# A change to a kernel

A Trainium2 kernel in raw Bass. Each change is traced through the code before it is run; then its result is given, and at the end why.

## The inputs

The reference program's inputs, by name, type and shape:

~~~text
L0_attn_hidden_states: float32 [8, 256, 256]
L0_attn_Wq: float32 [2048, 256]
L0_attn_Wk: float32 [2048, 256]
L0_attn_Wv: float32 [2048, 256]
L0_attn_Wg: float32 [2048, 256]
L0_attn_Wo: float32 [256, 2048]
L0_attn_Ws1: float32 [16, 256]
L0_attn_Ws2: float32 [1024, 16]
L0_attn_bs2: float32 [1024]
L0_attn_g_norm_weight: float32 [128]
L0_ffn_gate_W_packed: int32 [2048, 128]
L0_ffn_gate_scales: float32 [2048, 8]
L0_ffn_up_W_packed: int32 [2048, 128]
L0_ffn_up_scales: float32 [2048, 8]
L0_ffn_down_W_packed: int32 [256, 1024]
L0_ffn_down_scales: float32 [256, 64]
~~~

## The kernel

This version passes the check below. Parts that the changes do not touch are left out, as marked.

~~~python
from contextlib import ExitStack
import numpy as np
import concourse.bass as bass
from concourse import mybir
F32 = mybir.dt.float32
F32R = mybir.dt.float32r
F16 = mybir.dt.float16
I32 = mybir.dt.int32
ALU = mybir.AluOpType
ACT = mybir.ActivationFunctionType
AX_X = mybir.AxisListType.X
P = 128
B, T, D = 8, 256, 256
H, DK, DV, M = 16, 128, 128, 64
RANK = 16
MLP = 2048
HP = H // 2
BP = B // 2
TOK = 2 * T
KT = D // P
NT = TOK // P
NF = MLP // HP
EPS = 1e-5
CLAMP = 32.0
SCALE = DK ** -0.5
GELU_A, GELU_C = 0.044715, 0.7978845608028654
STEPS = HP * BP
GROUP = 32
SLOT_K = 3 * GROUP
W_VG, W_QK, W_GU, W_OD = range(4)
def build(nc, x, w_qkvg, w_packed, w_scaled, w_slot, w_slot1, g_norm, rope_tab, out):
    with ExitStack() as ctx:
        def sb(name, shape, dt=F32):
            return ctx.enter_context(nc.sbuf_tensor(name, shape, dt))
        def sem(name):
            return ctx.enter_context(nc.semaphore(name))
        acc = sb("acc", [P, BP * NT, D])
# ... lines 38 to 42 left out
        wod = [sb(f"wod_{s}", [P, 4, D], F32R) for s in ("hi", "lo")]
# ... lines 44 to 54 left out
        ident = sb("ident", [P, P])
# ... lines 56 to 63 left out
        G = [sb(f"G{i}", [P, NT * 256]) for i in range(2)]
        th = [sb(f"th{i}", [P, 256]) for i in range(2)]
        At = [sb(f"At{i}", [P, 3, P]) for i in range(4)]
        Wt = [sb(f"Wt{i}", [P, 3, P]) for i in range(4)]
# ... lines 68 to 70 left out
        og = sb("og", [P, NT * 256])
        ogT = [[sb(f"ogT_{s}{h}", [P, TOK], F32R) for h in range(2)] for s in ("hi", "lo")]
        inter = [[sb(f"inter_{s}{e}", [P, TOK], F32R) for e in range(2)] for s in ("hi", "lo")]
# ... lines 74 to 77 left out
        rs = sb("rs", [P, 8])
        rs2 = sb("rs2", [P, 8])
        ms = sb("ms", [P, 8])
        msn = sb("msn", [P, 8])
        mse = sb("mse", [P, 8])
        rstd = sb("rstd", [P, 8])
        scal = sb("scal", [P, 8])
        mhalf = sb("mhalf", [P, 8])
        bns = sb("bns", [P, NT, 6])
        mv = sb("mv", [P, NT, 2])
        bank = [ctx.enter_context(nc.psum_tensor(f"bank{i}", [P, 512], F32)) for i in range(8)]
        pj = bank[0:4]
        sc = bank[4:6]
        rg = bank[6:8]
        x_in = [sem(f"x_in{i}") for i in range(BP)]
        raw_in, packed_in, scaled_in, ws2_in = sem("raw_in"), sem("packed_in"), sem("scaled_in"), sem("ws2_in")
        ws1_in, const_in, out_sent = sem("ws1_in"), sem("const_in"), sem("out_sent")
        A_full, S_full, W_full, E_full = sem("A_full"), sem("S_full"), sem("W_full"), sem("E_full")
        ok_full, K_full, pT_full, o_full, ogT_full, out_full = (
            sem("ok_full"), sem("K_full"), sem("pT_full"), sem("o_full"), sem("ogT_full"), sem("out_full"))
# ... lines 98 to 101 left out
        A_off, W_off, v_ready, gtanh, p_ready, osq_done = (
            sem("A_off"), sem("W_off"), sem("v_ready"), sem("gtanh"), sem("p_ready"), sem("osq_done"))
# ... lines 104 to 106 left out
        A_diag, W_diag, G_ready, okz_done, mx_done = (
            sem("A_diag"), sem("W_diag"), sem("G_ready"), sem("okz_done"), sem("mx_done"))
        rs_done, rs2_done, ms_done, msn_done, mse_done, scal_done = (
            sem("rs_done"), sem("rs2_done"), sem("ms_done"), sem("msn_done"),
            sem("mse_done"), sem("scal_done"))
        og_done, ogT_lo, acc_done, qe_ready = sem("og_done"), sem("ogT_lo"), sem("acc_done"), sem("qe_ready")
        ff_arg, ff_gelu, inter_done = sem("ff_arg"), sem("ff_gelu"), sem("inter_done")
        cos_done, sin_done, clip_done, scan_done, enz_ready = (
            sem("cos_done"), sem("sin_done"), sem("clip_done"), sem("scan_done"), sem("enz_ready"))
        code_step = sem("code_step")
        ws2_lo, h1_lo = sem("ws2_lo"), sem("h1_lo")
        bn_done, mv_done, var_done, xn_done, xl_done = (
            sem("bn_done"), sem("mv_done"), sem("var_done"), sem("xn_done"), sem("xl_done"))
        mlp_w, down_w = sem("mlp_w"), sem("down_w")
        roped, inter_lo, pow_done, w_lo = (
            sem("roped"), sem("inter_lo"), sem("pow_done"), sem("w_lo"))
        const_set, consts, ws1_lo, xpow_done = sem("const_set"), sem("consts"), sem("ws1_lo"), sem("xpow_done")
        x_rows = x.rearrange("b (n p) d -> p (b n) d", p=P)
        out_rows = out.rearrange("b (n p) d -> p (b n) d", p=P)
        raw_k = raw[:, :].rearrange("p (k n) -> p k n", k=KT)
        mlp_raw = raw[:, 0:1024].rearrange("p (k n) -> p k n", k=KT)
        od_raw = raw[:, 1024:2048]
        xn = [og[:, :].rearrange("p (n d) -> p n d", n=NT), G[1][:, :].rearrange("p (n d) -> p n d", n=NT),
              vS[1][:, :, :], og[:, :].rearrange("p (n d) -> p n d", n=NT)]
        ws1 = osq[:, 0:KT * P].rearrange("p (k n) -> p k n", k=KT)
        ws1_s = [ogT[s][0][:, 0:KT * P].rearrange("p (k n) -> p k n", k=KT) for s in range(2)]
        xhl = (xh, xl)
        def wait(eng, s, value):
            if not isinstance(value, int) or value > 0:
                eng.wait_ge(s, value)
        def tokens(bp, tile=None):
            return slice(bp * TOK, (bp + 1) * TOK) if tile is None else slice(
                bp * TOK + tile * P, bp * TOK + (tile + 1) * P)
        def each_stage(eng, stage):
            for hp in range(HP):
                for bp in range(BP):
                    stage(hp, bp, hp == bp == 0, hp == HP - 1 and bp == BP - 1)
        def three(pe, dst, stat, mov, start, stop):
            pe.matmul(dst, stat[0], mov[0], start=start, stop=False)
            pe.matmul(dst, stat[0], mov[1], start=False, stop=False)
            return pe.matmul(dst, stat[1], mov[0], start=False, stop=stop)
        block = ctx.enter_context(nc.Block())
        @block.sync
        def _(sp):
            for bp in range(BP):
                sp.dma_start(acc[:, bp * NT:(bp + 1) * NT, :],
                             x_rows[:, bp * NT:(bp + 1) * NT, :]).then_inc(x_in[bp], 16)
                if bp == 0:
                    sp.dma_start(ws1, w_slot1).then_inc(ws1_in, 16)
                    sp.dma_start(raw[:, :], w_qkvg[0]).then_inc(raw_in, 16)
                    sp.dma_start(ws2_raw[:, :], w_slot[0]).then_inc(ws2_in, 16)
                    sp.dma_start(rope[:, :, :], rope_tab).then_inc(const_in, 16)
                    sp.dma_start(gn[:, :], g_norm).then_inc(const_in, 16)
                if bp == 1:
                    sp.dma_start(packed[:, :], w_packed[0]).then_inc(packed_in, 16)
                    sp.dma_start(scaled[:, :], w_scaled[0]).then_inc(scaled_in, 16)
            for hp in range(HP - 1):
                sp.wait_ge(w_lo, 4 * hp + 4)
                sp.wait_ge(ws2_lo, 4 * hp + 4)
                sp.dma_start(ws2_raw[:, :], w_slot[hp + 1]).then_inc(ws2_in, 16)
                sp.dma_start(raw[:, :], w_qkvg[hp + 1]).then_inc(raw_in, 16)
                sp.dma_start(packed[:, :], w_packed[hp + 1]).then_inc(packed_in, 16)
                sp.dma_start(scaled[:, :], w_scaled[hp + 1]).then_inc(scaled_in, 16)
            for bp in range(BP):
                sp.wait_ge(acc_done, 2 * ((HP - 1) * BP + bp + 1))
                sp.dma_start(out_rows[:, bp * NT:(bp + 1) * NT, :],
                             acc[:, bp * NT:(bp + 1) * NT, :]).then_inc(out_sent, 16)
            sp.wait_ge(out_sent, 16 * BP)
        @block.tensor
        def _(pe):
            def project_vg(n, bp, hp, i, free):
                if i == 0:
                    wait(pe, w_lo, 4 * hp + W_VG + 1)
                if free:
                    pe.wait_ge(ff_gelu if i % 2 == 0 else inter_done, 2 * (n - 1) + i // 2 + 1)
                for k in range(KT):
                    mm = three(pe, pj[i][:, :], [a[:, k, tokens(bp, i)] for a in xhl],
                               [w[:, k, :] for w in wvg], k == 0, k == KT - 1)
                mm.then_inc(vg_full, 1)
            def project_qk(n, bp, hp, i):
                if i == 0:
                    wait(pe, w_lo, 4 * hp + W_QK + 1)
                pe.wait_ge(G_ready, 4 * n + i + 1)
                for k in range(KT):
                    mm = three(pe, pj[i][:, :], [w[:, k, i * P:(i + 1) * P] for w in wqk],
                               [a[:, k, tokens(bp)] for a in xhl], k == 0, k == KT - 1)
                mm.then_inc(qk_full, 1)
            def mlp_up(st, bp, hp, i):
                if i == 0:
                    wait(pe, w_lo, 4 * hp + W_GU + 1)
                pe.wait_ge(cos_done, 4 * st + i + 1)
                col = (i % 2 * 2 + i // 2) * P
                for k in range(KT):
                    mm = three(pe, pj[i][:, :], [w[:, k, col:col + P] for w in wgu],
                               [a[:, k, tokens(bp)] for a in xhl], k == 0, k == KT - 1)
                mm.then_inc(ffn_full, 1)
            def slot_scores(n, bp, hp):
                if bp == 0:
                    pe.wait_ge(ws2_lo, 4 * hp + 4)
                pe.matmul(sc[0][:, :] if n is not None else sc[1][:, :],
                          ws2[:, :], h1[:, bp, :], start=True, stop=True).then_inc(S_full, 1)
            def slot_transpose(dst, src):
                for i in range(NT):
                    mm = pe.transpose(dst[:, i * P:(i + 1) * P], src[:, i * P:(i + 1) * P], ident[:, :])
                mm.then_inc(E_full, 1)
            def scores(st, bp, i, hp):
                h, b = i // 2, i % 2
# ... lines 214 to 219 left out
                pe.matmul(dst[:, T:T + P], qkT[:, 2 * h + 1, t0 + P:t0 + T], qkT[:, 2 * h, t0 + P:t0 + T],
                          start=True, stop=True).then_inc(A_full, 1)
            def slot_reads(st):
                pe.wait_ge(A_off, 4 * st + 4)
                pe.wait_ge(J_ready, st + 1)
                for b in range(2):
# ... lines 226 to 229 left out
                                  start=True, stop=False)
                    for dst, a, m in halves:
                        mm = pe.matmul(dst[:, c + P:c + T], esJ[:, 2 * b + 1, m], a[:, 2, :], start=False, stop=True)
                mm.then_inc(ok_full, 1)
            def slot_rows(st):
                pe.wait_ge(okz_done, st + 1)
                dst = sc[1]
                for i in range(NT):
                    mm = pe.transpose(dst[:, i * P:(i + 1) * P], okz[:, i * P:(i + 1) * P], ident[:, :])
                mm.then_inc(K_full, 1)
            def slot_weights(st, bp, b):
                t0 = b * T
                pair = [(sc[h], slice(h * M, (h + 1) * M)) for h in range(2)]
                for dst, g in pair:
                    pe.matmul(dst[:, 0:T], esT[bp % 2][g, t0:t0 + P], qe[g, t0:t0 + T], start=True, stop=True)
                for dst, g in pair:
                    mm = pe.matmul(dst[:, T:T + P], esT[bp % 2][g, t0 + P:t0 + T], qe[g, t0 + P:t0 + T],
                                   start=True, stop=True)
                mm.then_inc(W_full, 2)
            def values(st, bp, b):
                pe.wait_ge(W_off, 4 * st + 2 * b + 2)
                for h in range(2):
                    w = Wt[2 * b + h]
                    v0 = vS[bp % 2][:, 2 * b, h * DV:(h + 1) * DV]
                    v1 = vS[bp % 2][:, 2 * b + 1, h * DV:(h + 1) * DV]
                    c = h * DV
                    pe.matmul(rg[b][:, c:c + DV], w[:, 0, :], v0, start=True, stop=True)
                    c += 256
                    pe.matmul(rg[b][:, c:c + DV], w[:, 1, :], v0, start=True, stop=False)
                    mm = pe.matmul(rg[b][:, c:c + DV], w[:, 2, :], v1, start=False, stop=True)
                mm.then_inc(o_full, 1)
            def gated_transpose(done):
                pe.wait_ge(og_done, 2 * done)
                for h in range(2):
                    for i in range(NT):
                        mm = pe.transpose(rg[h][:, i * P:(i + 1) * P],
                                          og[:, i * 256 + h * DV:i * 256 + (h + 1) * DV], ident[:, :])
                    mm.then_inc(ogT_full, 1)
            def outputs(done, b, hp, free_okz):
                if b == 0:
                    pe.wait_ge(ogT_hi, 2 * done)
                    pe.wait_ge(ogT_lo, 2 * done)
                    pe.wait_ge(inter_lo, 2 * done)
                    wait(pe, w_lo, 4 * hp + W_OD + 1)
                elif free_okz is not None:
                    pe.wait_ge(okz_done, free_okz)
                for tt in range(2):
                    cols = slice((2 * b + tt) * P, (2 * b + tt + 1) * P)
                    for s in range(4):
                        src = ogT if s < 2 else inter
                        mm = three(pe, rg[1 - b][:, tt * D:(tt + 1) * D],
                                   [src[u][s % 2][:, cols] for u in range(2)],
                                   [w[:, s, :] for w in wod], s == 0, s == 3)
                mm.then_inc(out_full, 1)
            def transpose_x(bp):
                pe.wait_ge(xn_done, bp + 1)
                for k in range(KT):
                    if bp == 1:
                        pe.wait_ge(xh_done, k + 1)
                        pe.wait_ge(xl_done, k + 1)
                    if bp == 2 and k == 0:
                        pe.wait_ge(h1_done, 4)
                        pe.wait_ge(h1_lo, 2)
                    if bp == 2 and k == 1:
                        pe.wait_ge(h1_done, 4)
                        pe.wait_ge(h1_lo, 2)
                    if bp == 3 and k == 0:
                        pe.wait_ge(okz_done, 1)
                    if bp == 3 and k == 1:
                        pe.wait_ge(J_ready, 2)
                    for i in range(NT):
                        mm = pe.transpose(rg[k][:, i * P:(i + 1) * P], xn[bp][:, i, k::KT], ident[:, :])
                    mm.then_inc(xT_full, 1)
            def slot_inner(bp, dst):
                pe.wait_ge(xl_done, KT * (bp + 1))
                pe.wait_ge(xh_done, KT * (bp + 1))
                for k in range(KT):
                    mm = three(pe, dst[:, :], [w[:, k, :] for w in ws1_s],
                               [a[:, k, tokens(bp)] for a in xhl], k == 0, k == KT - 1)
                mm.then_inc(h1_full, 1)
            pe.wait_ge(consts, 1)
            transpose_x(0)
# ... lines 312 to 327 left out
            def stage(hp, bp, first, last):
# ... lines 329 to 375 left out
                else:
                    pe.wait_ge(acc_done, 2 * st - 1)
                for i in range(NT):
                    mm = pe.transpose(rg[1][:, i * P:(i + 1) * P], sm[:, i * P:(i + 1) * P], ident[:, :])
                mm.then_inc(pT_full, 1)
                if not last:
                    project_qk(st + 1, nbp, nhp, 0)
                    project_qk(st + 1, nbp, nhp, 1)
                pe.wait_ge(qe_ready, st + 1)
                if not last:
                    pe.wait_ge(es_ready, st + 2)
                    slot_transpose(rg[1], esT[nbp % 2])
                    pe.wait_ge(clip_done, st + 2)
                slot_weights(st, bp, 0)
                if not last:
                    project_qk(st + 1, nbp, nhp, 2)
                if first:
                    transpose_x(3)
                pe.wait_ge(W_off, 4 * st + 2)
                slot_weights(st, bp, 1)
                if not last:
                    project_qk(st + 1, nbp, nhp, 3)
                pe.wait_ge(v_ready, 4 * st + 4)
                if first:
                    slot_inner(3, rg[1])
                else:
                    pe.wait_ge(acc_done, 2 * st)
                values(st, bp, 0)
                if first:
                    pe.wait_ge(h1_done, 8)
                    pe.wait_ge(h1_lo, 4)
                elif not last:
                    pe.wait_ge(J_ready, st + 2)
                values(st, bp, 1)
            each_stage(pe, stage)
            gated_transpose(STEPS)
            outputs(STEPS, 0, HP - 1, None)
            outputs(STEPS, 1, HP - 1, None)
        @block.scalar
        def _(act):
            def split_hi(hp, which):
                if which == W_VG:
                    wait(act, vg_full, 16 * hp)
                    act.wait_ge(raw_in, 16 * hp + 16)
                    dst, src = wvg[0][:, :, :], raw_k[:, :, 512:1024]
                elif which == W_QK:
                    wait(act, qk_full, 16 * hp)
                    act.wait_ge(raw_in, 16 * hp + 16)
                    dst, src = wqk[0][:, :, :], raw_k[:, :, 0:512]
                elif which == W_GU:
                    wait(act, ffn_full, 16 * hp)
                    act.wait_ge(mlp_w, 2 * hp + 2)
                    dst, src = wgu[0][:, :, :], mlp_raw
                else:
                    wait(act, out_full, 8 * hp)
                    act.wait_ge(out_w, hp + 1)
                    act.wait_ge(down_w, 2 * hp + 2)
                    dst, src = wod[0][:, :, :].rearrange("p s c -> p (s c)"), od_raw
                act.activation(dst, src, ACT.Copy).then_inc(w_hi, 1)
            def prepare_scales(hp):
                act.wait_ge(scaled_in, 16 * hp + 16)
                act.activation(scaled[:, 0:512], scaled[:, 0:512], ACT.Copy, scale=2.0 ** 14)
                act.activation(scaled[:, 512:768], scaled[:, 512:768], ACT.Copy, scale=2.0 ** 13).then_inc(scales_set, 1)
            def prepare_out(hp):
                act.wait_ge(w_lo, 4 * hp + W_QK + 1)
                act.activation(od_raw[:, 0:512], scaled[:, 768:1280], ACT.Copy, scale=gn[:, 0:1]).then_inc(out_w, 1)
            def split_slot(hp):
                wait(act, S_full, BP * hp)
                act.wait_ge(ws2_in, 16 * hp + 16)
                act.activation(ws2[:, :], ws2_raw[:, :], ACT.Copy).then_inc(ws2_hi, 1)
            def copy_v(n, par, i):
                act.wait_ge(vg_full, 4 * n + i + 1)
                if i == 0:
                    wait(act, o_full, 2 * (n - 1))
                act.activation(vS[par][:, i, :], pj[i][:, 0:256], ACT.Copy).then_inc(v_ready, 1)
                wait(act, G_ready, 4 * n + i - 1)
                act.activation(th[i % 2][:, :], pj[i][:, 256:512], ACT.Tanh, scale=0.5).then_inc(gtanh, 1)
            def swap_halves(n, i):
                act.wait_ge(qk_full, 4 * n + i + 1)
                wait(act, roped, 4 * n + i - 1)
                act.activation(xs[i % 2][0:64, :], pj[i][64:128, :], ACT.Copy)
                act.activation(xs[i % 2][64:128, :], pj[i][0:64, :], ACT.Copy).then_inc(swapped, 1)
            def slot_exp(n, par):
                act.wait_ge(clip_done, n + 1)
                act.activation(esT[par][:, :], esT[par][:, :], ACT.Exp).then_inc(es_ready, 1)
            def copy_J(n, src):
                act.wait_ge(E_full, n + 1)
                wait(act, ok_full, n)
                act.activation(esJ[:, :, :].rearrange("p n m -> p (n m)"), src, ACT.Copy).then_inc(J_ready, 1)
            def softmax_exp(st):
                act.wait_ge(mx_done, st + 1)
                wait(act, pT_full, st)
                wait(act, rs_done, st)
                src = sc[1]
                for g in range(8):
                    c = slice(g * M, (g + 1) * M)
                    ins = act.activation(sm[:, c], src[:, c], ACT.Exp, bias=mx[:, g:g + 1], accum_out=ssum[:, g:g + 1])
                ins.then_inc(p_ready, 1)
            def off_diagonal(diag, done, dst, st, i, scale):
                act.wait_ge(diag, 4 * st + i + 1)
                act.activation(dst[i][:, 1, :], sc[i % 2][:, P:2 * P], ACT.Copy,
                               scale=scale).then_inc(done, 1)
            def square_o(st, b):
                act.wait_ge(o_full, 2 * st + b + 1)
                wait(act, ms_done, 2 * st + b)
                act.activation(osq[:, :], rg[b][:, :], ACT.Square).then_inc(osq_done, 1)
            def gated_hi(done, h):
                act.wait_ge(ogT_full, 2 * (done - 1) + h + 1)
                wait(act, out_full, 2 * (done - 1))
                act.activation(ogT[0][h][:, :], rg[h][:, :], ACT.Copy).then_inc(ogT_hi, 1)
            def gate_square(st, e):
                act.wait_ge(ffn_full, 4 * st + 2 * e + 1)
                wait(act, inter_done, 2 * (st - 1) + e + 1)
                act.activation(ffa[e][:, :], pj[2 * e][:, :], ACT.Square,
                               scale=GELU_A ** 0.5).then_inc(ff_sq, 1)
            def gate_tanh(st, e):
                act.wait_ge(ff_arg, 2 * st + e + 1)
                act.activation(ffb[e][:, :], ffb[e][:, :], ACT.Tanh, scale=GELU_C).then_inc(ff_tanh, 1)
            def hidden_hi(st, e):
                act.wait_ge(inter_done, 2 * st + e + 1)
                wait(act, out_full, 2 * st)
                act.activation(inter[0][e][:, :], ffb[e][:, :], ACT.Copy).then_inc(inter_hi, 1)
            def x_hi(bp):
                for k in range(KT):
                    act.wait_ge(xT_full, KT * bp + k + 1)
                    act.activation(xh[:, k, tokens(bp)], rg[k][:, :], ACT.Copy).then_inc(xh_done, 1)
            def inner_copy(bp, src):
                act.wait_ge(h1_full, bp + 1)
                for g in range(2):
                    rows = slice(g * GROUP, g * GROUP + RANK)
                    act.activation(h1[rows, bp, :], src[rows, :], ACT.Copy).then_inc(h1_done, 1)
            act.wait_ge(ws1_in, 16)
            for k in range(KT):
                ins = act.activation(ws1_s[0][:, k, :], ws1[:, k, :], ACT.Copy)
            ins.then_inc(ws1_hi, 1)
            act.wait_ge(const_set, 4)
            split_hi(0, W_VG)
# ... lines 513 to 522 left out
            act.wait_ge(const_in, 32)
            act.activation(gn[:, :], gn[:, :], ACT.Copy, scale=0.5).then_inc(gn_half, 1)
            act.wait_ge(gn_half, 1)
            prepare_out(0)
            x_hi(1)
            swap_halves(0, 0)
            swap_halves(0, 1)
            copy_J(0, sc[0][:, :])
            split_hi(0, W_GU)
            swap_halves(0, 2)
            inner_copy(1, rg[0])
            swap_halves(0, 3)
            def stage(hp, bp, first, last):
                st = 4 * hp + bp
                npar = (bp + 1) % 2
                a_args = (A_diag, A_off, At, st)
                w_args = (W_diag, W_off, Wt, st)
                more = hp < HP - 1
                off_diagonal(*a_args, 0, SCALE)
                off_diagonal(*a_args, 1, SCALE)
                gate_square(st, 0)
                gate_tanh(st, 0)
                if bp == 1:
                    split_hi(hp, W_OD)
                if bp == 3 and more:
                    split_hi(hp + 1, W_VG)
                off_diagonal(*a_args, 2, SCALE)
                off_diagonal(*a_args, 3, SCALE)
                gate_square(st, 1)
# ... lines 552 to 556 left out
                    slot_exp(st + 1, npar)
                if first:
                    x_hi(2)
                if not last:
                    copy_v(st + 1, npar, 0)
                    copy_v(st + 1, npar, 1)
                if first:
                    inner_copy(2, rg[1])
                if bp == 3 and more:
                    split_hi(hp + 1, W_QK)
                    prepare_scales(hp + 1)
                    prepare_out(hp + 1)
                softmax_exp(st)
                if not last:
                    copy_v(st + 1, npar, 2)
                    copy_v(st + 1, npar, 3)
                hidden_hi(st, 0)
                hidden_hi(st, 1)
                if not last:
                    swap_halves(st + 1, 0)
                    swap_halves(st + 1, 1)
                    copy_J(st + 1, rg[1][:, :])
                off_diagonal(*w_args, 0, 1.0)
                off_diagonal(*w_args, 1, 1.0)
                if bp == 3 and more:
                    split_hi(hp + 1, W_GU)
                if bp == 2 and more:
                    split_slot(hp + 1)
                if not last:
                    swap_halves(st + 1, 2)
                if first:
                    x_hi(3)
                off_diagonal(*w_args, 2, 1.0)
                off_diagonal(*w_args, 3, 1.0)
                if not last:
                    swap_halves(st + 1, 3)
                if first:
                    inner_copy(3, rg[1])
                square_o(st, 0)
                square_o(st, 1)
            each_stage(act, stage)
            gated_hi(STEPS, 0)
            gated_hi(STEPS, 1)
        @block.vector
        def _(dve):
            cos = rope[:, 0, :].unsqueeze(1).to_broadcast([P, 2, T])
            sin = rope[:, 1, :].unsqueeze(1).to_broadcast([P, 2, T])
            def two(ap):
                return ap.rearrange("p (b t) -> p b t", b=2)
            def diagonal(full, done, dst, st, i, mask, used):
                dve.wait_ge(full, 4 * st + i + 1)
                wait(dve, *used)
                src = sc[i % 2][:, 0:3 * P].rearrange("p (n t) -> p n t", n=3)
                dve.tensor_tensor(dst[i][:, 0:3:2, :], src[:, 0:3:2, :], mask[:, :, :], ALU.mult).then_inc(done, 1)
            def sum_squares(st, b):
                dve.wait_ge(osq_done, 2 * st + b + 1)
                wait(dve, msn_done, st)
                dve.tensor_reduce(ms[:, 4 * b:4 * b + 4], osq[:, :].rearrange("p (g d) -> p g d", g=4),
                                  AX_X, ALU.add).then_inc(ms_done, 1)
            def norm_arg(done):
                dve.wait_ge(ms_done, 2 * done)
                dve.wait_ge(rs2_done, done)
                wait(dve, mse_done, done - 1)
                dve.tensor_tensor(msn[:, :], ms[:, :], rs2[:, :], ALU.mult).then_inc(msn_done, 1)
                dve.wait_ge(msn_done, done)
                wait(dve, pow_done, done - 1)
                dve.tensor_scalar(mse[:, :], msn[:, :], 1.0 / DV, EPS, ALU.mult, ALU.add).then_inc(mse_done, 1)
            def gate_scale(done):
                dve.wait_ge(pow_done, done)
                wait(dve, og_done, 2 * (done - 1))
                dve.tensor_tensor(scal[:, :], rstd[:, :], rs[:, :], ALU.mult).then_inc(scal_done, 1)
                dve.wait_ge(scal_done, done)
                wait(dve, ogT_full, 2 * (done - 1))
            def gate_o(par, b):
                for q in range(4):
                    c = slice((4 * b + q) * P, (4 * b + q + 1) * P)
                    ins = dve.scalar_tensor_tensor(
                        out=og[:, c], in0=rg[b][:, q * P:(q + 1) * P], scalar=scal[:, 4 * b + q:4 * b + q + 1],
                        in1=G[par][:, c], op0=ALU.mult, op1=ALU.mult)
                ins.then_inc(og_done, 1)
            def gated_lo(done, h):
                dve.wait_ge(ogT_hi, 2 * (done - 1) + h + 1)
                wait(dve, out_full, 2 * (done - 1))
                dve.tensor_tensor(ogT[1][h][:, :], rg[h][:, :], ogT[0][h][:, :].bitcast(F32),
                                  ALU.subtract).then_inc(ogT_lo, 1)
            def clip(n, par, src):
                dve.wait_ge(S_full, n + 1)
                wait(dve, W_full, 4 * (n - 1))
                wait(dve, scan_done, 2 * (n - 1))
                dve.tensor_scalar(esT[par][:, :], src, CLAMP, -CLAMP, ALU.min, ALU.max).then_inc(clip_done, 1)
# ... lines 647 to 659 left out
            def invert(n, par, b):
                dve.wait_ge(scan_done, 2 * n + b + 1)
                c = slice(b * T, (b + 1) * T)
                dve.reciprocal(enzT[par][:, c], enzT[par][:, c]).then_inc(enz_ready, 1)
            def softmax_in(st, par):
                dve.wait_ge(ok_full, st + 1)
                dve.wait_ge(enz_ready, 2 * st + 2)
                wait(dve, K_full, st)
                dve.tensor_tensor(okz[:, :], rg[0][:, :], enzT[par][:, :], ALU.mult).then_inc(okz_done, 1)
            def softmax_max(st):
                dve.wait_ge(K_full, st + 1)
                wait(dve, p_ready, st)
                dve.tensor_reduce(mx[:, :], sc[1][:, :].rearrange("p (g m) -> p g m", m=M),
                                  AX_X, ALU.max, negate=True).then_inc(mx_done, 1)
# ... lines 674 to 680 left out
            def add_share(done, bp, b):
                dve.wait_ge(out_full, 2 * (done - 1) + b + 1)
                wait(dve, acc_done, 2 * (done - 1) + b)
                a = acc[:, bp * NT + 2 * b:bp * NT + 2 * b + 2, :].rearrange("p n c -> p (n c)")
                dve.tensor_tensor(a, rg[1 - b][:, :], a, ALU.add).then_inc(acc_done, 1)
            def gate_arg(st, e):
                dve.wait_ge(ff_sq, 2 * st + e + 1)
                wait(dve, inter_lo, 2 * (st - 1) + e + 1)
                dve.scalar_tensor_tensor(out=ffb[e][:, :], in0=ffa[e][:, :], scalar=1.0, in1=pj[2 * e][:, :],
                                         op0=ALU.add, op1=ALU.mult).then_inc(ff_arg, 1)
            def gate_gelu(st, e):
                dve.wait_ge(ff_tanh, 2 * st + e + 1)
                dve.scalar_tensor_tensor(out=ffa[e][:, :], in0=ffb[e][:, :], scalar=1.0, in1=pj[2 * e][:, :],
                                         op0=ALU.add, op1=ALU.mult).then_inc(ff_gelu, 1)
            def hidden(st, e):
                dve.wait_ge(ff_gelu, 2 * st + e + 1)
                dve.wait_ge(ffn_full, 4 * st + 2 * e + 2)
                dve.tensor_tensor(ffb[e][:, :], pj[2 * e + 1][:, :], ffa[e][:, :], ALU.mult).then_inc(inter_done, 1)
            def slot_query(st, par):
                dve.wait_ge(pT_full, st + 1)
                wait(dve, W_full, 4 * st)
                dve.tensor_tensor(qe[:, :], rg[1][:, :], enzT[par][:, :], ALU.mult).then_inc(qe_ready, 1)
            def rope_cos(n, i):
                dve.wait_ge(swapped, 4 * n + i + 1)
                wait(dve, roped, 4 * n + i - 1)
                dve.tensor_tensor(two(ra[i % 2][:, :]), two(pj[i][:, :]), cos, ALU.mult).then_inc(cos_done, 1)
            def rope_sin(n, i):
                dve.tensor_tensor(two(xs[i % 2][:, :]), two(xs[i % 2][:, :]), sin, ALU.mult).then_inc(sin_done, 1)
            def decode(hp, part):
                if part == 0:
                    dve.wait_ge(packed_in, 16 * hp + 16)
                    ins = dve.tensor_scalar(packed[:, :], packed[:, :], 0xFF, None, ALU.bitwise_and)
                else:
                    dve.wait_ge(code_step, 5 * hp + part)
                if part == 1:
                    ins = dve.scalar_tensor_tensor(out=codes[:, :], in0=packed[:, :], scalar=12, in1=packed[:, :],
                                                   op0=ALU.logical_shift_left, op1=ALU.bitwise_or)
                if part == 2:
                    ins = dve.tensor_scalar(packed[:, :], codes[:, :], 9, 0x0E000E00, ALU.logical_shift_left,
                                            ALU.bitwise_and)
                if part == 3:
                    ins = dve.tensor_scalar(codes[:, :], codes[:, :], 12, -0x7FFF8000, ALU.logical_shift_left,
                                            ALU.bitwise_and)
                if part == 4:
                    ins = dve.tensor_tensor(packed[:, :], packed[:, :], codes[:, :], ALU.bitwise_or)
                ins.then_inc(code_step, 1)
# ... lines 727 to 744 left out
            def x_lo(bp):
                for k in range(KT):
                    dve.wait_ge(xh_done, KT * bp + k + 1)
                    dve.tensor_tensor(xl[:, k, tokens(bp)], rg[k][:, :], xh[:, k, tokens(bp)].bitcast(F32),
                                      ALU.subtract).then_inc(xl_done, 1)
            def slot_lo(hp):
                rows = slice(GROUP, 2 * GROUP)
                dve.wait_ge(ws2_hi, hp + 1)
                dve.tensor_tensor(ws2[rows, :], ws2_raw[rows, :], ws2[rows, :].bitcast(F32),
                                   ALU.subtract).then_inc(ws2_lo, 4)
            def inner_lo(bp, src):
                dve.wait_ge(h1_done, 2 * bp + 2)
                dve.tensor_tensor(h1[2 * GROUP:2 * GROUP + RANK, bp, :], src[0:RANK, :],
                                  h1[0:RANK, bp, :].bitcast(F32), ALU.subtract).then_inc(h1_lo, 1)
            normalise(0)
            x_lo(0)
# ... lines 761 to 773 left out
            x_lo(1)
            cumulate(0, 0)
            dve.wait_ge(const_in, 32)
            for i in range(4):
                rope_cos(0, i)
                rope_sin(0, i)
                if i == 2:
                    inner_lo(1, rg[0])
            def stage(hp, bp, first, last):
                st = 4 * hp + bp
                par, npar, pbp = bp % 2, (bp + 1) % 2, (bp - 1) % BP
                more = hp < HP - 1
                a_args = (A_full, A_diag, At, st)
                w_args = (W_full, W_diag, Wt, st)
                if bp == 3 and more:
                    slot_lo(hp + 1)
                diagonal(*a_args, 0, mask_a, (ok_full, st))
                if not first:
                    sum_squares(st - 1, 1)
                diagonal(*a_args, 1, mask_a, (ok_full, st))
                if first:
                    invert(0, 0, 0)
                else:
                    norm_arg(st)
                gate_arg(st, 0)
                if first:
# ... lines 800 to 863 left out
                if not last:
                    rope_cos(st + 1, 2)
                    rope_sin(st + 1, 2)
                    rope_cos(st + 1, 3)
                    rope_sin(st + 1, 3)
                if first:
                    inner_lo(3, rg[1])
                sum_squares(st, 0)
                if bp == 1 and more:
                    decode(hp + 1, 1)
                if bp == 2 and more:
                    decode(hp + 1, 3)
            each_stage(dve, stage)
            sum_squares(STEPS - 1, 1)
            norm_arg(STEPS)
            gate_scale(STEPS)
            gate_o((BP - 1) % 2, 0)
            gate_o((BP - 1) % 2, 1)
            gated_lo(STEPS, 0)
            gated_lo(STEPS, 1)
            add_share(STEPS, BP - 1, 0)
            add_share(STEPS, BP - 1, 1)
        @block.gpsimd
        def _(pool):
            def split_lo(hp, which):
                pool.wait_ge(w_hi, 4 * hp + which + 1)
                if which == W_VG:
                    dst, src, hi = wvg[1][:, :, :], raw_k[:, :, 512:1024], wvg[0][:, :, :]
                elif which == W_QK:
                    dst, src, hi = wqk[1][:, :, :], raw_k[:, :, 0:512], wqk[0][:, :, :]
                elif which == W_GU:
                    dst, src, hi = wgu[1][:, :, :], mlp_raw, wgu[0][:, :, :]
                else:
                    dst, src, hi = (wod[1][:, :, :].rearrange("p s c -> p (s c)"), od_raw,
                                    wod[0][:, :, :].rearrange("p s c -> p (s c)"))
                pool.tensor_tensor(dst, src, hi.bitcast(F32), ALU.subtract).then_inc(w_lo, 1)
            def dequantise(hp, which):
                halves = packed[:, :].bitcast(F16).rearrange("p (n two) -> p n two", two=2)
                pool.wait_ge(code_step, 5 * hp + 5)
                pool.wait_ge(scales_set, hp + 1)
                if which == W_GU:
                    pool.wait_ge(w_lo, 4 * hp + W_QK + 1)
                    for k in range(KT):
                        pool.tensor_tensor(mlp_raw[:, k, :], halves[:, 0:512, k], scaled[:, 0:512],
                                           ALU.mult).then_inc(mlp_w, 1)
                else:
                    for e in range(2):
                        pool.tensor_tensor(od_raw[:, 512 + e * D:512 + (e + 1) * D], halves[:, 512:768, e],
                                           scaled[:, 512:768], ALU.mult).then_inc(down_w, 1)
            def rotate(n, i):
                pool.wait_ge(cos_done, 4 * n + i + 1)
                pool.wait_ge(sin_done, 4 * n + i + 1)
                wait(pool, A_full, 4 * n)
                pool.tensor_tensor(qkT[:, i, :], ra[i % 2][:, :], xs[i % 2][:, :], ALU.add).then_inc(roped, 1)
            def norm_pow(done):
                pool.wait_ge(mse_done, done)
                wait(pool, scal_done, done - 1)
                pool.tensor_tensor(rstd[:, :], mse[:, :], mhalf[:, :], ALU.pow).then_inc(pow_done, 1)
            def hidden_lo(st, e):
                pool.wait_ge(inter_hi, 2 * st + e + 1)
                pool.tensor_tensor(inter[1][e][:, :], ffb[e][:, :], inter[0][e][:, :].bitcast(F32),
                                   ALU.subtract).then_inc(inter_lo, 1)
# ... lines 926 to 939 left out
            def x_pow(bp):
                pool.wait_ge(var_done, bp + 1)
                if bp:
                    pool.wait_ge(xn_done, bp)
                pool.tensor_tensor(rstd[:, 0:NT], mse[:, 0:NT], mhalf[:, 0:NT], ALU.pow).then_inc(xpow_done, 1)
# ... lines 945 to 955 left out
            rotate(0, 3)
            def stage(hp, bp, first, last):
                st = 4 * hp + bp
                more = hp < HP - 1
                if first:
                    x_pow(2)
                else:
                    norm_pow(st)
                if bp == 1:
                    dequantise(hp, W_OD)
                    split_lo(hp, W_OD)
                if bp == 3 and more:
                    split_lo(hp + 1, W_VG)
                    split_lo(hp + 1, W_QK)
                if first:
                    x_pow(3)
                if bp == 3 and more:
                    dequantise(hp + 1, W_GU)
                hidden_lo(st, 0)
                hidden_lo(st, 1)
                if not last:
                    for i in range(4):
                        rotate(st + 1, i)
                        if i == 1 and bp == 3 and more:
                            split_lo(hp + 1, W_GU)
            each_stage(pool, stage)
            norm_pow(STEPS)
def lay_out(a):
    c = np.ascontiguousarray
    def heads(w):
        return w.reshape(HP, 2, P, P, KT).transpose(0, 3, 4, 1, 2)
    q, k, v, g = (heads(a[f"L0_attn_{n}"]) for n in ("Wq", "Wk", "Wv", "Wg"))
    qk = np.stack([q, k], axis=4).reshape(HP, P, KT, 512)
    vg = np.stack([v, g], axis=3).reshape(HP, P, KT, 512)
    qkvg = np.concatenate([qk, vg], axis=3).reshape(HP, P, KT * 1024)
    def units(w):
        return w.reshape(HP, P, 2, w.shape[1]).transpose(0, 3, 2, 1).reshape(HP, w.shape[1], 2 * P)
    down = a["L0_ffn_down_W_packed"].reshape(D, HP, P).transpose(1, 2, 0)
    packed = np.concatenate([units(a["L0_ffn_gate_W_packed"]), units(a["L0_ffn_up_W_packed"]), down], axis=2)
    rep = P // (D // 32)
    gs, us = (np.repeat(units(a[f"L0_ffn_{n}_scales"]), rep, axis=1) for n in ("gate", "up"))
    ds = np.repeat(a["L0_ffn_down_scales"].reshape(D, HP, 8).transpose(1, 2, 0), rep, axis=1)
    wo = a["L0_attn_Wo"].reshape(D, HP, 2, P).transpose(1, 3, 2, 0).reshape(HP, P, 2 * D)
    scaled = np.concatenate([gs, us, ds, wo], axis=2)
    slot = np.zeros((HP, SLOT_K, P), a["L0_attn_Ws2"].dtype)
    slot1 = np.zeros((P, KT, P), a["L0_attn_Ws1"].dtype)
    for g in range(0, SLOT_K, GROUP):
        slot[:, g:g + RANK] = a["L0_attn_Ws2"].reshape(HP, P, RANK).transpose(0, 2, 1)
        slot[:, g + RANK] = a["L0_attn_bs2"].reshape(HP, P)
        slot1[:, :, g:g + RANK] = a["L0_attn_Ws1"].reshape(RANK, P, KT).transpose(1, 2, 0)
    return {"x": c(a["L0_attn_hidden_states"]), "w_qkvg": c(qkvg), "w_packed": c(packed), "w_scaled": c(scaled),
            "w_slot": c(slot), "w_slot1": slot1, "g_norm": c(a["L0_attn_g_norm_weight"].reshape(P, 1))}
def rope_table():
    pos = np.arange(T, dtype=np.float32)
    inv = (1.0 / np.power(np.float32(10000.0), np.arange(0, DK, 2, dtype=np.float32) / np.float32(DK))).astype(np.float32)
    ang = inv[:, None] * pos[None, :]
    cos, sin = np.cos(ang).astype(np.float32), np.sin(ang).astype(np.float32)
    return np.ascontiguousarray(np.stack([np.concatenate([cos, cos]), np.concatenate([-sin, sin])], axis=1))
def kernel(**inputs):
# ... lines 1015 to 1019 left out
    args = [nc.dram_tensor(f"in_{n}", a.shape, mybir.dt.from_np(a.dtype), kind="ExternalInput").ap()
            for n, a in arrays.items()]
    out = nc.dram_tensor("out_0", (B, T, D), F32, kind="ExternalOutput").ap()
# ... lines 1023 to 1026 left out
~~~

## The check

Each version is built for the chip and then run in the instruction-level simulator with its race detector on. The run must end, and the outputs must be finite and agree with the reference within bounds. A version can fail by a data race, a semaphore race, a deadlock, NaN or inf, wrong values, a read of memory that it has not written, or a refusal by the build. The simulator fills memory that was never written with NaN and refuses most reads of bytes that still belong to an earlier tile.

## Change 1, to the kernel above

~~~diff
--- before.py
+++ after.py
@@ -122,6 +122,7 @@
             sem("roped"), sem("inter_lo"), sem("pow_done"), sem("w_lo"))
         const_set, consts, ws1_lo, xpow_done = sem("const_set"), sem("consts"), sem("ws1_lo"), sem("xpow_done")
         x_rows = x.rearrange("b (n p) d -> p (b n) d", p=P)
+        last_hi, last_lo = sem("last_hi"), sem("last_lo")
         out_rows = out.rearrange("b (n p) d -> p (b n) d", p=P)
         raw_k = raw[:, :].rearrange("p (k n) -> p k n", k=KT)
         mlp_raw = raw[:, 0:1024].rearrange("p (k n) -> p k n", k=KT)
@@ -137,6 +138,12 @@
         def tokens(bp, tile=None):
             return slice(bp * TOK, (bp + 1) * TOK) if tile is None else slice(
                 bp * TOK + tile * P, bp * TOK + (tile + 1) * P)
+        def weight_bank(st, i):
+            return pj[i] if st == STEPS - 1 and i > 1 else sc[i % 2]
+        def score_bank(st, i):
+            return sc[i % 2]
+        def last_bank(b, h):
+            return (sc if b == 0 else rg)[h]
         def each_stage(eng, stage):
             for hp in range(HP):
                 for bp in range(BP):
@@ -167,11 +174,15 @@
                 sp.dma_start(raw[:, :], w_qkvg[hp + 1]).then_inc(raw_in, 16)
                 sp.dma_start(packed[:, :], w_packed[hp + 1]).then_inc(packed_in, 16)
                 sp.dma_start(scaled[:, :], w_scaled[hp + 1]).then_inc(scaled_in, 16)
-            for bp in range(BP):
+            for bp in range(BP - 1):
                 sp.wait_ge(acc_done, 2 * ((HP - 1) * BP + bp + 1))
                 sp.dma_start(out_rows[:, bp * NT:(bp + 1) * NT, :],
                              acc[:, bp * NT:(bp + 1) * NT, :]).then_inc(out_sent, 16)
-            sp.wait_ge(out_sent, 16 * BP)
+            for b in range(2):
+                rows = slice((BP - 1) * NT + 2 * b, (BP - 1) * NT + 2 * b + 2)
+                sp.wait_ge(acc_done, 2 * STEPS - 1 + b)
+                sp.dma_start(out_rows[:, rows, :], acc[:, rows, :]).then_inc(out_sent, 16)
+            sp.wait_ge(out_sent, 16 * (BP + 1))
         @block.tensor
         def _(pe):
             def project_vg(n, bp, hp, i, free):
@@ -239,7 +250,7 @@
                 mm.then_inc(K_full, 1)
             def slot_weights(st, bp, b):
                 t0 = b * T
-                pair = [(sc[h], slice(h * M, (h + 1) * M)) for h in range(2)]
+                pair = [(weight_bank(st, 2 * b + h), slice(h * M, (h + 1) * M)) for h in range(2)]
                 for dst, g in pair:
                     pe.matmul(dst[:, 0:T], esT[bp % 2][g, t0:t0 + P], qe[g, t0:t0 + T], start=True, stop=True)
                 for dst, g in pair:
@@ -281,6 +292,25 @@
                                    [src[u][s % 2][:, cols] for u in range(2)],
                                    [w[:, s, :] for w in wod], s == 0, s == 3)
                 mm.then_inc(out_full, 1)
+            def last_transpose(b):
+                pe.wait_ge(og_done, 2 * STEPS - 1 + b)
+                for h in range(2):
+                    for i in (2 * b, 2 * b + 1):
+                        mm = pe.transpose(last_bank(b, h)[:, i % 2 * P:(i % 2 + 1) * P],
+                                          og[:, i * 256 + h * DV:i * 256 + (h + 1) * DV], ident[:, :])
+                    mm.then_inc(ogT_full, 1)
+            def last_outputs(b, units):
+                for tt in range(2):
+                    cols = slice((2 * b + tt) * P, (2 * b + tt + 1) * P)
+                    for s in units:
+                        src = ogT if s < 2 else inter
+                        if tt == 0 and s < 2:
+                            pe.wait_ge(last_hi, 2 * b + s + 1)
+                            pe.wait_ge(last_lo, 2 * b + s + 1)
+                        mm = three(pe, pj[2 * b + tt][:, 0:D], [src[u][s % 2][:, cols] for u in range(2)],
+                                   [w[:, s, :] for w in wod], s == 2, s == 1)
+                    if s == 1:
+                        mm.then_inc(out_full, 1)
             def transpose_x(bp):
                 pe.wait_ge(xn_done, bp + 1)
                 for k in range(KT):
@@ -391,8 +421,14 @@
                     project_qk(st + 1, nbp, nhp, 2)
                 if first:
                     transpose_x(3)
-                pe.wait_ge(W_off, 4 * st + 2)
+                if last:
+                    pe.wait_ge(inter_done, 2 * STEPS)
+                else:
+                    pe.wait_ge(W_off, 4 * st + 2)
                 slot_weights(st, bp, 1)
+                if last:
+                    pe.wait_ge(inter_lo, 2 * STEPS)
+                    last_outputs(0, (2, 3))
                 if not last:
                     project_qk(st + 1, nbp, nhp, 3)
                 pe.wait_ge(v_ready, 4 * st + 4)
@@ -408,9 +444,10 @@
                     pe.wait_ge(J_ready, st + 2)
                 values(st, bp, 1)
             each_stage(pe, stage)
-            gated_transpose(STEPS)
-            outputs(STEPS, 0, HP - 1, None)
-            outputs(STEPS, 1, HP - 1, None)
+            last_outputs(1, (2, 3))
+            for b in range(2):
+                last_transpose(b)
+                last_outputs(b, (0, 1))
         @block.scalar
         def _(act):
             def split_hi(hp, which):
@@ -471,9 +508,9 @@
                     c = slice(g * M, (g + 1) * M)
                     ins = act.activation(sm[:, c], src[:, c], ACT.Exp, bias=mx[:, g:g + 1], accum_out=ssum[:, g:g + 1])
                 ins.then_inc(p_ready, 1)
-            def off_diagonal(diag, done, dst, st, i, scale):
+            def off_diagonal(diag, done, dst, st, bank_of, i, scale):
                 act.wait_ge(diag, 4 * st + i + 1)
-                act.activation(dst[i][:, 1, :], sc[i % 2][:, P:2 * P], ACT.Copy,
+                act.activation(dst[i][:, 1, :], bank_of(st, i)[:, P:2 * P], ACT.Copy,
                                scale=scale).then_inc(done, 1)
             def square_o(st, b):
                 act.wait_ge(o_full, 2 * st + b + 1)
@@ -535,8 +572,8 @@
             def stage(hp, bp, first, last):
                 st = 4 * hp + bp
                 npar = (bp + 1) % 2
-                a_args = (A_diag, A_off, At, st)
-                w_args = (W_diag, W_off, Wt, st)
+                a_args = (A_diag, A_off, At, st, score_bank)
+                w_args = (W_diag, W_off, Wt, st, weight_bank)
                 more = hp < HP - 1
                 off_diagonal(*a_args, 0, SCALE)
                 off_diagonal(*a_args, 1, SCALE)
@@ -566,12 +603,15 @@
                     split_hi(hp + 1, W_QK)
                     prepare_scales(hp + 1)
                     prepare_out(hp + 1)
+                if last:
+                    hidden_hi(st, 0)
+                    hidden_hi(st, 1)
                 softmax_exp(st)
                 if not last:
                     copy_v(st + 1, npar, 2)
                     copy_v(st + 1, npar, 3)
-                hidden_hi(st, 0)
-                hidden_hi(st, 1)
+                    hidden_hi(st, 0)
+                    hidden_hi(st, 1)
                 if not last:
                     swap_halves(st + 1, 0)
                     swap_halves(st + 1, 1)
@@ -595,18 +635,21 @@
                 square_o(st, 0)
                 square_o(st, 1)
             each_stage(act, stage)
-            gated_hi(STEPS, 0)
-            gated_hi(STEPS, 1)
+            for b in range(2):
+                for h in range(2):
+                    act.wait_ge(ogT_full, 2 * (STEPS - 1) + 2 * b + h + 1)
+                    act.activation(ogT[0][h][:, b * 256:(b + 1) * 256], last_bank(b, h)[:, 0:256],
+                                   ACT.Copy).then_inc(last_hi, 1)
         @block.vector
         def _(dve):
             cos = rope[:, 0, :].unsqueeze(1).to_broadcast([P, 2, T])
             sin = rope[:, 1, :].unsqueeze(1).to_broadcast([P, 2, T])
             def two(ap):
                 return ap.rearrange("p (b t) -> p b t", b=2)
-            def diagonal(full, done, dst, st, i, mask, used):
+            def diagonal(full, done, dst, st, bank_of, i, mask, used):
                 dve.wait_ge(full, 4 * st + i + 1)
                 wait(dve, *used)
-                src = sc[i % 2][:, 0:3 * P].rearrange("p (n t) -> p n t", n=3)
+                src = bank_of(st, i)[:, 0:3 * P].rearrange("p (n t) -> p n t", n=3)
                 dve.tensor_tensor(dst[i][:, 0:3:2, :], src[:, 0:3:2, :], mask[:, :, :], ALU.mult).then_inc(done, 1)
             def sum_squares(st, b):
                 dve.wait_ge(osq_done, 2 * st + b + 1)
@@ -783,8 +826,8 @@
                 st = 4 * hp + bp
                 par, npar, pbp = bp % 2, (bp + 1) % 2, (bp - 1) % BP
                 more = hp < HP - 1
-                a_args = (A_full, A_diag, At, st)
-                w_args = (W_full, W_diag, Wt, st)
+                a_args = (A_full, A_diag, At, st, score_bank)
+                w_args = (W_full, W_diag, Wt, st, weight_bank)
                 if bp == 3 and more:
                     slot_lo(hp + 1)
                 diagonal(*a_args, 0, mask_a, (ok_full, st))
@@ -873,16 +916,43 @@
                     decode(hp + 1, 1)
                 if bp == 2 and more:
                     decode(hp + 1, 3)
+            def last_gate(b):
+                c = slice(4 * b, 4 * b + 4)
+                dve.wait_ge(ms_done, 2 * STEPS - 1 + b)
+                if b == 0:
+                    dve.wait_ge(rs2_done, STEPS)
+                    dve.wait_ge(pow_done, STEPS - 1)
+                dve.tensor_tensor(msn[:, c], ms[:, c], rs2[:, c], ALU.mult).then_inc(msn_done, 1)
+                dve.wait_ge(msn_done, STEPS + b)
+                dve.tensor_scalar(mse[:, c], msn[:, c], 1.0 / DV, EPS, ALU.mult, ALU.add).then_inc(mse_done, 1)
+                if b == 0:
+                    sum_squares(STEPS - 1, 1)
+                dve.wait_ge(pow_done, STEPS + b)
+                if b == 0:
+                    dve.wait_ge(og_done, 2 * (STEPS - 1))
+                    dve.wait_ge(ogT_full, 2 * (STEPS - 1))
+                dve.tensor_tensor(scal[:, c], rstd[:, c], rs[:, c], ALU.mult).then_inc(scal_done, 1)
+                dve.wait_ge(scal_done, STEPS + b)
+                gate_o((BP - 1) % 2, b)
+            def last_gated_lo(b):
+                for h in range(2):
+                    dve.wait_ge(last_hi, 2 * b + h + 1)
+                    dve.tensor_tensor(ogT[1][h][:, b * 256:(b + 1) * 256], last_bank(b, h)[:, 0:256],
+                                      ogT[0][h][:, b * 256:(b + 1) * 256].bitcast(F32), ALU.subtract).then_inc(last_lo, 1)
+            def last_share(b):
+                for tt in range(2):
+                    i = 2 * b + tt
+                    dve.wait_ge(out_full, 2 * (STEPS - 1) + i + 1)
+                    a = acc[:, (BP - 1) * NT + i, :]
+                    ins = dve.tensor_tensor(a, pj[i][:, 0:D], a, ALU.add)
+                ins.then_inc(acc_done, 1)
             each_stage(dve, stage)
-            sum_squares(STEPS - 1, 1)
-            norm_arg(STEPS)
-            gate_scale(STEPS)
-            gate_o((BP - 1) % 2, 0)
-            gate_o((BP - 1) % 2, 1)
-            gated_lo(STEPS, 0)
-            gated_lo(STEPS, 1)
-            add_share(STEPS, BP - 1, 0)
-            add_share(STEPS, BP - 1, 1)
+            last_gate(0)
+            last_gate(1)
+            last_gated_lo(0)
+            last_gated_lo(1)
+            last_share(0)
+            last_share(1)
         @block.gpsimd
         def _(pool):
             def split_lo(hp, which):
@@ -979,7 +1049,12 @@
                         if i == 1 and bp == 3 and more:
                             split_lo(hp + 1, W_GU)
             each_stage(pool, stage)
-            norm_pow(STEPS)
+            for b in range(2):
+                c = slice(4 * b, 4 * b + 4)
+                pool.wait_ge(mse_done, STEPS + b)
+                if b == 0:
+                    pool.wait_ge(scal_done, STEPS - 1)
+                pool.tensor_tensor(rstd[:, c], mse[:, c], mhalf[:, c], ALU.pow).then_inc(pow_done, 1)
 def lay_out(a):
     c = np.ascontiguousarray
     def heads(w):
~~~

### Trace

1. Hunks, in order.
- Semaphores `last_hi`, `last_lo` are added.
- `weight_bank`, `score_bank`, `last_bank` are added: banks `sc`, and for step 31 `pj[2]`, `pj[3]`, plus `rg`.
- Sync: the last batch pair's store is split in two, on `acc_done` 63 and 64; `out_sent` total is 80.
- `slot_weights` takes its banks from `weight_bank`.
- `last_transpose` and `last_outputs` are new: `sc`, `rg`, `pj[0..3]`, `ogT_full`, `out_full`.
- PE stage: in the last step `W_off` is replaced by `inter_done` 64; then `inter_lo` 64 and `last_outputs(0,(2,3))`.
- PE tail is replaced.
- ScalarE: `off_diagonal` takes `bank_of`, the arg tuples grow, `hidden_hi` moves ahead of `softmax_exp` in the last step, and the tail is rewritten.
- VectorE: `diagonal` takes `bank_of`; `last_gate`, `last_gated_lo` and `last_share` replace the tail.
- GpSimd: the last `norm_pow` is split in column halves.

2. Numbers: STEPS = 32, the last st = 31. Before the tail, `og_done`, `ogT_full`, `out_full`, `acc_done` stand at 62 and `msn_done`, `mse_done`, `pow_done`, `scal_done` at 31.

3. Call shapes. The tuples now end in `score_bank` or `weight_bank`, so `diagonal(*a_args, 0, mask_a, (ok_full, st))` binds st, bank_of, i, mask, used. `off_diagonal(*w_args, 2, 1.0)` binds likewise. For st < 31 both functions give `sc[i % 2]`, as before. At st = 31, `weight_bank` gives `sc[0]`, `sc[1]` for i = 0, 1 and `pj[2]`, `pj[3]` for i = 2, 3. For the weight products, writer, VectorE reader and ScalarE reader all use the same function.

4. Does the second `slot_weights` overwrite live data in `pj[2]`, `pj[3]`? Their last readers are `gate_square(31,1)`, `gate_arg`, `gate_gelu(31,1)` on `pj[2]` and `hidden(31,1)` on `pj[3]`. `hidden` waits for `ff_gelu`, which descends from `ff_sq` through `ff_tanh`, and increments `inter_done` to 64. `pe.wait_ge(inter_done, 2 * STEPS)` covers every one. The dropped wait `W_off` 126 guarded `sc`, which this call no longer writes. The two row halves (partitions 0-63 and 64-127) go to separate banks, so the row-tile collision that the Trainium skill's PSUM page describes does not arise. Columns 0:384 are all written before VectorE reads 0:128 and 256:384.

5. `last_outputs(0,(2,3))` opens groups in `pj[0]`, `pj[1]`. Their last readers, `gate_gelu(31,0)` and `hidden(31,0)`, precede `inter_done` 64. `inter` is complete at `inter_lo` 64, since `hidden_lo` follows `inter_hi`. `wod` for hp = 7 was split at bp = 1 of that hp, and its low part is `w_lo` 32. `gated_transpose`/`outputs` for earlier steps run in omitted stage lines; `outputs` itself carries `w_lo, 4 * hp + W_OD + 1`, and hp is 7 for step 30's output. That wait is in hand.

6. Is the accumulation broken by splitting it? Flags are `s == 2` start and `s == 1` stop. Per bank the order is 2, 3, later 0, 1: one start. The PSUM page says a start clears bits over its own 2 KiB bank; each tile tt has its own bank `pj[2b+tt]`, and nothing else is started there in between. For `pj[2]`, `pj[3]` the start comes in `last_outputs(1,(2,3))`, after `values(31,3,1)` waited for `W_off` 128. That is ScalarE's read of `pj[3]`, itself after `W_diag` 128. Both readers are finished.

7. Could the earlier `hidden_hi` deadlock ScalarE? It now waits for `inter_done` 64 and `out_full` 62 ahead of `softmax_exp`, which gives `p_ready`. `gate_tanh(31,1)` is not in the printed lines after the gap, so it belongs to omitted lines 552-556, earlier on ScalarE. A cycle would need VectorE's `hidden(31,1)`, or PE's `outputs` with b = 1, to sit behind a wait for `p_ready`. Both positions are in the omitted stage lines and cannot be read. Printed hints: `outputs` b = 1 waits only for `okz_done`, the same event that precedes `slot_rows`, and it precedes the printed part that transposes `sm`. Nothing printed makes the cycle; the question stays as a residual risk.

8. `inter_lo` 64 wait on PE: GpSimd's `hidden_lo(31,·)` needs `inter_hi`, given before `softmax_exp` and therefore before PE's transposes of `sm`. GpSimd's preceding `norm_pow(31)` needs `mse_done` 31 from `norm_arg(31)`, early in VectorE's stage. No cycle here.

9. `last_gate(0)`. `ms_done` 63 comes from `sum_squares(31,0)`. `rs2_done` 32 and `pow_done` 31 cover the read of `rs2` and the reuse of `mse` and `msn` (GpSimd's power 31 followed `mse_done` 31). `msn_done` becomes 32 and is waited for; `mse_done` becomes 32. `sum_squares(31,1)` then waits for `osq_done` 64; `square_o(31,1)` waits for `ms_done` 63, already met, and writes `osq`. `ms[4:8]` is free since `msn_done` 31. GpSimd waits for `mse_done` 32 and `scal_done` 31, then gives `pow_done` 32. VectorE's `scal` reuse waits for `og_done` 62, and `og` reuse for `ogT_full` 62. `scal_done` 32 is waited for, then `gate_o` gives `og_done` 63.

10. `last_gate(1)`: `ms_done` 64, `msn_done` 33, `mse_done` 33, `pow_done` 33, `scal_done` 33, `og_done` 64. Columns 4:8 are disjoint from the first half. GpSimd's second trip overwrites `rstd[4:8]`, last read in scale 31, covered by its `scal_done` 31.

11. `last_transpose(0)` writes `sc` after `og_done` 63. Earlier readers of `sc` were weights 0 and 1, and `values(31,3,0)` waited for `W_off` 126. `last_transpose(1)` writes `rg` after `og_done` 64, which follows both `gate_o` reads; `square_o` was earlier by `osq_done`. `ogT_full` runs 63 to 66, which are ScalarE's four wait values.

12. ScalarE overwrites `ogT[0]` without an `out_full` wait of its own. `hidden_hi(31,0)` on the same engine waited for `out_full` 62, and PE's `outputs(31)` had waited for `ogT_lo` 62, so VectorE's read is also past. `last_gated_lo` follows `last_hi`, hence is covered transitively.

13. Tail order. PE's `last_outputs(0,(0,1))` needs `last_lo` 2; VectorE reaches `last_gated_lo(0)` after `last_gate(1)`, which needs nothing from PE beyond `values`. Then `last_transpose(1)`, `last_hi` 3 and 4, `last_lo` 3 and 4, and the outputs. `out_full` is 63, 64, 65, 66; `last_share` waits for 62 + i + 1. Every wait is reachable.

14. `last_share`: `acc[:, 12 + i, :]` and `pj[i][:, 0:256]` are both [128, 256]. Those rows were last written by share 28; `add_share(31)` waited for `acc_done` 61 on VectorE. `acc_done` 63 and 64 release rows 12-13 and 14-15 to the stores. Five stores give `out_sent` 80.

15. Weighing: every printed access is ordered and every count matches. The riskiest new access is the weight product in `pj[2]`, `pj[3]`, closed by `pe.wait_ge(inter_done, 2 * STEPS)`. The one alternative is a cycle around the moved `hidden_hi`, depending on unseen order. The forecast is a pass, with deadlock as the chief doubt.

Verdict before the run: it passes the check (chance of passing: 82 in 100).

### Result

The version passed the check. It also gave the right result on a Trainium2 chip.

## Why change 1 passed

A near version failed with a data race:

~~~text
PsumBankConflict: PSUM bank conflict (core 0): DVE READ(bank4) and the earlier Activation READ(bank4) both use PSUM bank 4, partitions 0-31, and nothing orders them: the earlier instruction is Activation instruction #1491 and engine DVE is only synchronized with Activation instructions through #1490.
Prior Instruction I-10434 : ACT Activation wait:S[ogT_full]>=64 out=[dt.float32r@ogT_hi1_set:[[512, 128], [1, 256]]] in=[dt.float32@bank4_set+256:[[512, 128], [1, 256]], 0, 1, 0] func=ActivationFunctionType.Copy  update:S[last_hi]++1
[cut]
~~~

From that version to this one:

~~~diff
--- before.py
+++ after.py
@@ -143,4 +143,6 @@
         def score_bank(st, i):
             return sc[i % 2]
+        def last_bank(b, h):
+            return (sc if b == 0 else rg)[h]
         def each_stage(eng, stage):
             for hp in range(HP):
@@ -295,8 +297,7 @@
                 for h in range(2):
                     for i in (2 * b, 2 * b + 1):
-                        c = h * 256 + i % 2 * P
-                        mm = pe.transpose(sc[b][:, c:c + P], og[:, i * 256 + h * DV:i * 256 + (h + 1) * DV],
-                                          ident[:, :])
-                mm.then_inc(ogT_full, 2)
+                        mm = pe.transpose(last_bank(b, h)[:, i % 2 * P:(i % 2 + 1) * P],
+                                          og[:, i * 256 + h * DV:i * 256 + (h + 1) * DV], ident[:, :])
+                    mm.then_inc(ogT_full, 1)
             def last_outputs(b, units):
                 for tt in range(2):
@@ -638,5 +639,5 @@
                 for h in range(2):
                     act.wait_ge(ogT_full, 2 * (STEPS - 1) + 2 * b + h + 1)
-                    act.activation(ogT[0][h][:, b * 256:(b + 1) * 256], sc[b][:, h * 256:(h + 1) * 256],
+                    act.activation(ogT[0][h][:, b * 256:(b + 1) * 256], last_bank(b, h)[:, 0:256],
                                    ACT.Copy).then_inc(last_hi, 1)
         @block.vector
@@ -937,5 +938,5 @@
                 for h in range(2):
                     dve.wait_ge(last_hi, 2 * b + h + 1)
-                    dve.tensor_tensor(ogT[1][h][:, b * 256:(b + 1) * 256], sc[b][:, h * 256:(h + 1) * 256],
+                    dve.tensor_tensor(ogT[1][h][:, b * 256:(b + 1) * 256], last_bank(b, h)[:, 0:256],
                                       ogT[0][h][:, b * 256:(b + 1) * 256].bitcast(F32), ALU.subtract).then_inc(last_lo, 1)
             def last_share(b):
~~~

The easiest place to break was the tail's split of `ogT`. ScalarE copies a transposed block to `ogT[0]`, then VectorE reads the same PSUM block for `ogT[1]`. VectorE waits only for `last_hi, 2 * b + h + 1`, so ScalarE may already be reading block h = 1 while VectorE reads block h = 0.

`return (sc if b == 0 else rg)[h]` keeps this right: the four blocks lie in `sc[0]`, `sc[1]`, `rg[0]` and `rg[1]`. PE also increments `ogT_full` per h, after both transposes of that bank, and VectorE reads a bank only after ScalarE's copy of that same bank.

The near version put both halves in `sc[b]`, at columns `h * 256`. Its message names ScalarE #1491, waiting `ogT_full` >= 64 (62 + 0 + 1 + 1, so b = 0, h = 1), reading bank4 at +256. VectorE, synchronised only through #1490, read bank4: likely the h = 0 subtraction.

The message applies the rule per bank, on partitions 0-31. The Trainium skill's PSUM page states the same for the chip: two engines on one bank and quadrant collide, disjoint columns and two reads included.

The earlier users of these banks are closed by `W_off` 126 for `sc` and `og_done` 64 for `rg`.

The trace in hindsight. The forecast was right, but the trace did not test the decisive risk. Step 12 orders VectorE's subtraction after the matching `last_hi`; it does not ask whether ScalarE's next read shares that bank. Step 11 places the transposes in `sc` and `rg` and checks their earlier users, without giving separate banks per h as the reason it holds. Step 15 names `pj[2]`, `pj[3]` as riskiest, where its closing line is sound.



Step 7's position of `gate_tanh(31,1)`, VectorE's `hidden(31,1)` and `outputs` rested on left-out stage lines; step 5 also relied on omitted calls. The pass settles step 7's doubt of a cycle around the moved `hidden_hi`: none occurs.

To carry over. When ScalarE and VectorE read PSUM blocks in a pipeline with one semaphore count per block, check that the block one reads next is in a different bank or quadrant from the block the other is still reading, or that a wait orders the two reads; disjoint columns of one bank and quadrant are not enough.
